# Building six of the thirty-two lag-matrix chunks on chip (ScalarE exponentials plus a GpSimd diagonal correction) instead of loading them by DMA, with moved weight loads

A Trainium2 kernel in raw Bass, reviewed for correctness before it was run.

## The reference

~~~python
import numpy as np
import jax
import jax.numpy as jnp
def _softmax(x, axis=-1):
    return jax.nn.softmax(x, axis=axis)
def _gelu(x):
    return jax.nn.gelu(x, approximate=True)
def _silu(x):
    return jax.nn.silu(x)
def _sigmoid(x):
    return jax.nn.sigmoid(x)
def _layernorm(x, axis=-1, eps=1e-05):
    m = jnp.mean(x, axis=axis, keepdims=True)
    v = jnp.var(x, axis=axis, keepdims=True)
    return (x - m) / jnp.sqrt(v + eps)
def _scatter_add(tgt, idx, src, axis=0):
    return tgt.at[idx].add(src)
def _segment_sum(src, seg, n):
    return jax.ops.segment_sum(src, seg, n)
kernel_name = 'mk_flamingo_gated_d1_seqx_r4_1289a8'
def setup_inputs(seed: int=0):
    np.random.seed(seed)
    _w = jnp.asarray
    def _rec_inputs():
        import jax
        import jax.numpy as jnp
        _rk = jax.random.key(seed)
        x = -0.0003929 + 0.9999 * jax.random.normal(jax.random.fold_in(_rk, 1), (32, 128, 256), jnp.float32)
        _lenS = 128 - jax.random.randint(jax.random.fold_in(_rk, 7), (32,), 0, max(1, 128 // 4) + 1, jnp.int32)
        _lenS2 = 128 - jax.random.randint(jax.random.fold_in(_rk, 8), (32,), 0, max(1, 128 // 4) + 1, jnp.int32)
        _ctx_1024P = jax.random.normal(jax.random.fold_in(_rk, 11), (32, 16, 256), jnp.float32)
        _ctx_1024c = jax.random.dirichlet(jax.random.fold_in(_rk, 511), 0.3 * jnp.ones((16,), jnp.float32), (32, 128))
        _ctx_1024t = jnp.einsum('bsk,bkd->bsd', _ctx_1024c, _ctx_1024P)
        _ctx_1024t = _ctx_1024t * jax.lax.rsqrt(jnp.mean(jnp.square(_ctx_1024t)) + 1e-12) * 0.953939
        ctx_1024 = 2.81802e-05 + 1.00001 * (_ctx_1024t + 0.3 * jax.random.normal(jax.random.fold_in(_rk, 611), (32, 128, 256), jnp.float32))
        _g = jax.random.normal(jax.random.fold_in(_rk, 9001), (2, 1), jnp.float32)
        _g = jnp.sign(_g) * jnp.maximum(jnp.abs(_g), 1.0) + (_g == 0) * 1.0
        g_xattn = _g[0]
        g_ffn = _g[1]
        return (x, ctx_1024, g_xattn, g_ffn)
    x, ctx_1024, g_xattn, g_ffn = _rec_inputs()
    def _L0_xattn_setup():
        import jax, jax.numpy as jnp
        import numpy as np
        B_SZ, T_LEN, C_DIM = (4, 1024, 256)
        def _wkv_scan(ek, v, ew):
            def step(carry, xt):
                A, Bd = carry
                ekt, vt = xt
                out = (A, Bd)
                A2 = ew * A + ekt * vt
                B2 = ew * Bd + ekt
                return ((A2, B2), out)
            init = (jnp.zeros_like(ek[:, 0]), jnp.zeros_like(ek[:, 0]))
            xs = (jnp.moveaxis(ek, 1, 0), jnp.moveaxis(v, 1, 0))
            _, (A, Bd) = jax.lax.scan(step, init, xs)
            return (jnp.moveaxis(A, 0, 1), jnp.moveaxis(Bd, 0, 1))
        def _birwkv(r, k, v, w, u):
            wc = w.reshape(-1)
            uc = u.reshape(-1)
            ew = jnp.exp(wc)
            ek = jnp.exp(k)
            Af, Bf = _wkv_scan(ek, v, ew)
            Ab, Bb = _wkv_scan(ek[:, ::-1], v[:, ::-1], ew)
            Ab = Ab[:, ::-1]
            Bb = Bb[:, ::-1]
            cur = jnp.exp(uc + k)
            wkv = (Af + Ab + cur * v) / (Bf + Bb + cur)
            return jax.nn.sigmoid(r) * wkv
        key = jax.random.key(seed)
        k1, k2, k3, k4, k5 = jax.random.split(key, 5)
        r = jax.random.normal(k1, (B_SZ, T_LEN, C_DIM), dtype=jnp.float32)
        k = jax.random.normal(k2, (B_SZ, T_LEN, C_DIM), dtype=jnp.float32)
        v = jax.random.normal(k3, (B_SZ, T_LEN, C_DIM), dtype=jnp.float32)
        w = -(0.3 + jax.random.uniform(k4, (1, 1, C_DIM), dtype=jnp.float32))
        u = jax.random.normal(k5, (1, 1, C_DIM), dtype=jnp.float32) * 0.1
        return {'r': r, 'k': k, 'v': v, 'w': w, 'u': u}
    _L0_xattn_all = _L0_xattn_setup()
    _L0_xattn_in = {k: v for k, v in _L0_xattn_all.items() if k in ('w', 'u')}
    del _L0_xattn_all
    def _L0_ffn_setup():
        import jax, jax.numpy as jnp
        import numpy as np
        QMAX = 127.0
        def _ste_round(v):
            return v + jax.lax.stop_gradient(jnp.round(v) - v)
        def _act_fake_quant(x, clip_factor):
            scale = jax.nn.sigmoid(clip_factor) * jnp.max(jnp.abs(x)) / QMAX
            return jnp.clip(_ste_round(x / scale), -QMAX - 1.0, QMAX) * scale
        def _weight_fake_quant(w):
            scale = jnp.max(jnp.abs(w), axis=1, keepdims=True) / QMAX
            return jnp.clip(_ste_round(w / scale), -QMAX - 1.0, QMAX) * scale
        key = jax.random.key(seed)
        k1, k2, k3, k4 = jax.random.split(key, 4)
        B, S, H, I = (8, 2048, 256, 704)
        return {'x': jax.random.normal(k1, (B, S, H), dtype=jnp.float32), 'clip_x': jnp.full((1,), 4.0, dtype=jnp.float32), 'clip_down': jnp.full((1,), 4.0, dtype=jnp.float32), 'w_gate': jax.random.normal(k2, (I, H), dtype=jnp.float32) * 0.02, 'w_up': jax.random.normal(k3, (I, H), dtype=jnp.float32) * 0.02, 'w_down': jax.random.normal(k4, (H, I), dtype=jnp.float32) * 0.02}
    _L0_ffn_all = _L0_ffn_setup()
    _L0_ffn_in = {k: v for k, v in _L0_ffn_all.items() if k in ('clip_x', 'clip_down', 'w_gate', 'w_up', 'w_down')}
    del _L0_ffn_all
    return {'x': x, 'ctx_1024': ctx_1024, 'g_xattn': g_xattn, 'g_ffn': g_ffn, 'L0_xattn_w': _L0_xattn_in['w'], 'L0_xattn_u': _L0_xattn_in['u'], 'L0_ffn_clip_x': _L0_ffn_in['clip_x'], 'L0_ffn_clip_down': _L0_ffn_in['clip_down'], 'L0_ffn_w_gate': _L0_ffn_in['w_gate'], 'L0_ffn_w_up': _L0_ffn_in['w_up'], 'L0_ffn_w_down': _L0_ffn_in['w_down']}
def reference(x, ctx_1024, g_xattn, g_ffn, L0_xattn_w, L0_xattn_u, L0_ffn_clip_x, L0_ffn_clip_down, L0_ffn_w_gate, L0_ffn_w_up, L0_ffn_w_down):
    import jax
    import jax.numpy as jnp
    def _L0_xattn_ref(r, k, v, w, u):
        import jax, jax.numpy as jnp
        import numpy as np
        B_SZ, T_LEN, C_DIM = (4, 1024, 256)
        def _wkv_scan(ek, v, ew):
            def step(carry, xt):
                A, Bd = carry
                ekt, vt = xt
                out = (A, Bd)
                A2 = ew * A + ekt * vt
                B2 = ew * Bd + ekt
                return ((A2, B2), out)
            init = (jnp.zeros_like(ek[:, 0]), jnp.zeros_like(ek[:, 0]))
            xs = (jnp.moveaxis(ek, 1, 0), jnp.moveaxis(v, 1, 0))
            _, (A, Bd) = jax.lax.scan(step, init, xs)
            return (jnp.moveaxis(A, 0, 1), jnp.moveaxis(Bd, 0, 1))
        def _birwkv(r, k, v, w, u):
            wc = w.reshape(-1)
            uc = u.reshape(-1)
            ew = jnp.exp(wc)
            ek = jnp.exp(k)
            Af, Bf = _wkv_scan(ek, v, ew)
            Ab, Bb = _wkv_scan(ek[:, ::-1], v[:, ::-1], ew)
            Ab = Ab[:, ::-1]
            Bb = Bb[:, ::-1]
            cur = jnp.exp(uc + k)
            wkv = (Af + Ab + cur * v) / (Bf + Bb + cur)
            return jax.nn.sigmoid(r) * wkv
        return _birwkv(r, k, v, w, u)
    def _L0_ffn_ref(x, clip_x, clip_down, w_gate, w_up, w_down):
        import jax, jax.numpy as jnp
        import numpy as np
        QMAX = 127.0
        def _ste_round(v):
            return v + jax.lax.stop_gradient(jnp.round(v) - v)
        def _act_fake_quant(x, clip_factor):
            scale = jax.nn.sigmoid(clip_factor) * jnp.max(jnp.abs(x)) / QMAX
            return jnp.clip(_ste_round(x / scale), -QMAX - 1.0, QMAX) * scale
        def _weight_fake_quant(w):
            scale = jnp.max(jnp.abs(w), axis=1, keepdims=True) / QMAX
            return jnp.clip(_ste_round(w / scale), -QMAX - 1.0, QMAX) * scale
        xq = _act_fake_quant(x, clip_x[0])
        gate = jnp.einsum('bsh,ih->bsi', xq, _weight_fake_quant(w_gate))
        up = jnp.einsum('bsh,ih->bsi', xq, _weight_fake_quant(w_up))
        h = _act_fake_quant(jax.nn.silu(gate) * up, clip_down[0])
        return jnp.einsum('bsi,hi->bsh', h, _weight_fake_quant(w_down))
    x = x + jnp.tanh(g_xattn[0]) * _L0_xattn_ref(_layernorm(x, axis=-1), ctx_1024, ctx_1024, L0_xattn_w, L0_xattn_u)
    x = x + jnp.tanh(g_ffn[0]) * _L0_ffn_ref(_layernorm(x, axis=-1), L0_ffn_clip_x, L0_ffn_clip_down, L0_ffn_w_gate, L0_ffn_w_up, L0_ffn_w_down)
    return x
_drawn_inputs = setup_inputs
def setup_inputs(seed=0):
    import zlib
    import numpy as np
    out = dict(_drawn_inputs(seed))
    spreads = {}
    factors = {'L0_xattn_u': 8.0}
    for name, (base, spread) in spreads.items():
        noise = np.random.default_rng([zlib.crc32(name.encode()), seed]).standard_normal(out[name].shape)
        drawn = base * np.exp(spread * noise) if base else spread * noise
        out[name] = jnp.asarray(drawn.astype(out[name].dtype))
    for name, factor in factors.items():
        out[name] = (out[name] * factor).astype(out[name].dtype)
    return out
~~~

## The kernel before

This version passed the check below.

Parts that the change does not touch are left out, as marked.

~~~python
from contextlib import ExitStack
import concourse.bass as bass
from concourse import mybir
ALU = mybir.AluOpType
ACT = mybir.ActivationFunctionType
AX = mybir.AxisListType
F32 = mybir.dt.float32
BF16 = mybir.dt.bfloat16
I8 = mybir.dt.int8
P = 128
QMAX = 127.0
EPS = 1e-5
def wait(engine, semaphore, value):
    if isinstance(value, int) and value <= 0:
        return
    engine.wait_ge(semaphore, value)
def gated_rwkv_ffn(nc, x, ctx_kv, g_xattn, g_ffn, w, u, clip_x, clip_down, w_gate, w_up, w_down, out):
    SEQS, T, C = x.shape
    I = w_gate.shape[0]
    CH = C // P
    GS = 4
    GROUPS = SEQS // GS
    UNIT = GS * T
    GC = GS * C
    TOK = SEQS * T
    KI = I // P
    IR = I - KI * P
    KA = KI + 1
    BT = 1024
    BLOCKS = TOK // BT
    HB = KI * BT + BT // 2
    CK = 8
    CHUNKS = C // CK
    PAIRS = CHUNKS // 2
    CG = C // P
    LAGS = 2 * T - 1
    SLOTS = 6
    BANKS = 6
    HALF = CK * SEQS
    assert T == P and IR == P // 2 and UNIT == 512 and CH == 2 and 2 * HALF == 512 and CG == 2
    with ExitStack() as stack:
        def sb(name, shape, dt=F32):
            return stack.enter_context(nc.sbuf_tensor(name, shape, dt))
        def sem(name):
            return stack.enter_context(nc.semaphore(name))
        x_all = sb("x_all", [P, SEQS * C])
        z_t = sb("z_t", [P, CH, TOK])
        xq = sb("xq", [P, 2, 2, CH, 512], BF16)
        wgT = sb("wgT", [P, CH, KA * P], BF16)
        wuT = sb("wuT", [P, CH, KA * P], BF16)
        wdT = sb("wdT", [P, KA, C], BF16)
        w_scale = sb("w_scale", [P, 2, KA])
        ident = sb("ident", [P, P])
        ident_b = sb("ident_b", [P, P], BF16)
        ones = sb("ones", [P, P])
        flip = sb("flip", [P, P])
        small = sb("small", [P, 64])
        peaks = sb("peaks", [P, GROUPS])
        h_peaks = sb("h_peaks", [P, BLOCKS * KA])
        down_row = sb("down_row", [P, 2, C])
        silu_out = sb("silu_out", [P, 2, BT])
        up_out = sb("up_out", [P, BT])
        hidden = sb("hidden", [P, BLOCKS * HB])
        h8_space = sb("h8_space", [P, 2 * HB // 4])
        WC = KA * C
        w_int = sb("w_int", [P, WC], I8)
        w_intb = sb("w_intb", [P, WC], BF16)
        ekp = hidden[:, 0:2 * SEQS * C]
        ek, pk = [ekp.rearrange("p (c q b) -> p q c b", q=2, b=SEQS)[:, q, :, :] for q in range(2)]
        at = 2 * SEQS * C
        ring = [hidden[:, at + i * GC:at + (i + 1) * GC] for i in range(SLOTS)]
        assert at + SLOTS * GC <= BLOCKS * HB and CK * T == GC
        def lag_tile(j):
            return ring[(GROUPS + j) % SLOTS].rearrange("p (g t) -> p g t", t=T)
        z_all = hidden[:, 0:SEQS * C]
        z_flat = z_t[:, :, :].rearrange("p h n -> p (h n)")
        ez = z_flat.rearrange("p (b c) -> p b c", c=C)
        late = silu_out[:, :, :].rearrange("p s n -> p (s n)")
        den = h8_space[:, WC:WC + 2 * 512].rearrange("p (s n) -> p s n", s=2)
        rden = late[:, 0:2 * 512].rearrange("p (s n) -> p s n", s=2)
        mixed = late[:, 2 * 512:4 * 512].rearrange("p (s c b) -> p s c b", s=2, b=SEQS)
        lnd = up_out[:, 0:512]
        lag_w = up_out[:, 512:512 + CG * LAGS].rearrange("p (i j) -> p i j", i=CG)
        lag_row = down_row[:, :, :].rearrange("p j c -> p (j c)")[:, 0:LAGS]
        xq_flat = xq[:, :, :, :, :].rearrange("p a b c d -> p (a b c d)").bitcast(F32)
        w_nat = [xq_flat[:, 0:WC], h8_space[:, 0:WC], xq_flat[:, 0:WC]]
        x8 = hidden[:, (BLOCKS - 1) * HB:(BLOCKS - 1) * HB + TOK // 2].bitcast(I8).rearrange("p (g h n) -> p g h n", h=CH, n=512)
        xq_late = [z_flat[:, i * TOK:i * TOK + BT].bitcast(BF16).rearrange("p (j h n) -> p j h n", h=CH, n=512)
                   for i in range(2)]
        def whole_x(b):
            return xq[:, b, :, :, :] if b < 2 else xq_late[b - 2]
        hq = z_flat[:, 0:HB].bitcast(BF16).rearrange("p (s n) -> p s n", s=2)
        ffn = [tile.rearrange("p (s n) -> p s n", s=4) for tile in (z_flat[:, HB:HB + 4 * 512], late)]
        h8 = h8_space[:, :].bitcast(I8).rearrange("p (s n) -> p s n", s=2)
        silu_even = [silu_out[:, 0, :], h8_space[:, 0:BT]]
        up_even = [up_out[:, :], h8_space[:, BT:2 * BT]]
        lag_dram = nc.dram_tensor("lag_w", [P, CG * LAGS], F32, kind="Internal")
        ps = stack.enter_context(nc.psum_tensor("ps", [P, 8, 512], F32))
        TURN = 6
        def z_bank(g):
            return (2, 6, 0)[g % 3]
        def pieces(b):
# ... lines 103 to 106 left out
        EVEN = (KA + 1) // 2
        ODD = KA // 2
        SUMS = TOK // (2 * T)
# ... lines 110 to 117 left out
        S = {n: small[:, i:i + 1] for i, n in enumerate(names)}
# ... lines 119 to 122 left out
        w_inv = sb("w_inv", [P, 2, KA])
        down_diag = sb("down_diag", [P, CH, P])
        mix_scale = sb("mix_scale", [P, 2, KA])
        bn1 = sb("bn1", [P, GS, 6])
        mv1 = sb("mv1", [P, SEQS, 2])
        ve1 = sb("ve1", [P, GS])
        rs1 = sb("rs1", [P, GS])
        nr1 = sb("nr1", [P, SEQS])
        mr1 = sb("mr1", [P, SEQS])
        bn2 = sb("bn2", [P, SEQS, 2, 6])
        mv2 = sb("mv2", [P, SEQS, 2])
        ve2 = sb("ve2", [P, GS])
        rs2 = sb("rs2", [P, SEQS])
        nr2 = sb("nr2", [P, SEQS])
        mr2 = sb("mr2", [P, SEQS])
        consts = sb("consts", [P, 3, GS])
        s = {n: sem(n) for n in (
            "gate_in", "up_in", "down_in", "g_x_in", "g_f_in", "clx_in", "cld_in", "w_in", "u_in",
            "ones_set", "ident_set", "flip_set", "lags_set", "lag_done", "lag_stored",
            "tanh_done", "clips_done", "prep",
            "w_rec", "w_quant", "w_cast", "w_turned", "w_stored",
            "ctx_back", "ek_done", "pk_done", "ab_done", "den_done", "ln_done", "rden_done", "mix_done", "x1_done",
            "bn1_done", "mv1_done", "ve1_done", "rs1_done", "sc1_done",  "ez_done",
            "bn2_done", "mv2_done", "ve2_done", "rs2_done", "sc2_done", "z_done", "z_last", "zT", "z_kept", "peak_done",
            "top_done", "topT",
            "scale_x", "x8_done", "xq_done", "xq_cast", "gate_done", "up_done", "silu_done", "up_kept", "h_even", "h_odd",
            "hpeak_done", "h_top_done", "h_topT", "row_ps",
            "h8_done", "hq_done", "down_done", "ffn_done", "sum_done", "dve_sum_done", "out_done")}
        x_in = [sem(f"x_in{g}") for g in range(GROUPS)]
        ring_in = [sem(f"ring_in{i}") for i in range(SLOTS)]
        weights_in = s["gate_in"], s["up_in"], s["down_in"]
        block = stack.enter_context(nc.Block())
        x_v = x.rearrange("b t c -> t b c")
        ctx_v = ctx_kv.rearrange("b t c -> t b c")
        out_v = out.rearrange("b t c -> t b c")
        def seqs(tile, first, n):
            return tile[:, first * C:(first + n) * C].rearrange("p (b c) -> p b c", c=C)
        def half_bank(j, q):
            return ps[:, j % BANKS, :].rearrange("p (c q b) -> p q c b", q=2, b=SEQS)[:, q, :, :]
        @block.sync
        def _(sp):
# ... lines 164 to 166 left out
            def load_ctx(g):
                if g >= SLOTS:
                    sp.wait_ge(s["ctx_back"], g - SLOTS + 1)
                sp.dma_start(ring[g % SLOTS].rearrange("p (b c) -> p b c", c=C),
                             ctx_v[:, g * GS:(g + 1) * GS, :]).then_inc(ring_in[g % SLOTS], 16)
            def load_x(g):
                sp.dma_start(seqs(x_all, g * GS, GS), x_v[:, g * GS:(g + 1) * GS, :]).then_inc(x_in[g], 16)
            def load_lags(j):
                before = GROUPS + j - SLOTS
                if before < GROUPS:
                    sp.wait_ge(s["ctx_back"], before + 1)
                else:
                    sp.wait_ge(s["ab_done"], before - GROUPS + 1)
                src = bass.AP(lag_dram, j * CK * LAGS, [[1, P], [LAGS, CK], [1, T]])
                sp.dma_start(lag_tile(j), src).then_inc(ring_in[(GROUPS + j) % SLOTS], 16)
            def load_weights(m):
                if m < 2:
                    src = (w_gate, w_up)[m]
                    rows = w_nat[m].rearrange("p (k c) -> p k c", c=C)
                    sp.dma_start(rows[:, 0:KI, :],
                                 src[0:KI * P, :].rearrange("(k p) c -> p k c", p=P)).then_inc(weights_in[m], 16)
                    for half in range(2):
                        sp.dma_start(rows[half * IR:(half + 1) * IR, KI, :],
                                     src[KI * P:I, :]).then_inc(weights_in[m], 16)
                else:
                    down, src = w_nat[m].rearrange("p (h i) -> p h i", h=CH), w_down.rearrange("(h p) i -> p h i", p=P)
                    sp.wait_ge(s["w_quant"], 1)
                    sp.dma_start(down[:, :, 0:I], src).then_inc(weights_in[m], 16)
                    sp.dma_start(down[:, :, I:KA * P], src[:, :, KI * P:I]).then_inc(weights_in[m], 16)
            with nc.allow_non_contiguous_dma("256 values, once"):
                sp.dma_start(wu[:, 0:CG], w.rearrange("a b (p i) -> p (a b i)", i=CG)).then_inc(s["w_in"], 16)
                sp.dma_start(wu[:, CG:2 * CG], u.rearrange("a b (p i) -> p (a b i)", i=CG)).then_inc(s["u_in"], 16)
            load_values("g_x", g_xattn)
            for g in range(GROUPS):
                load_x(g)
            for g in range(GROUPS):
                load_ctx(g)
            sp.wait_ge(s["lag_stored"], 16)
            for j in range(CHUNKS):
                load_lags(j)
                if j == 5:
                    load_weights(0)
                if j == 9:
                    load_weights(1)
                if j == 18:
                    load_weights(2)
                if j == 20:
                    load_values("g_f", g_ffn)
                    load_values("clx", clip_x)
                    load_values("cld", clip_down)
            for n in range(SUMS):
                if n in dve_sums:
                    sp.wait_ge(s["dve_sum_done"], dve_sums.index(n) + 1)
                else:
                    sp.wait_ge(s["sum_done"], pool_sums.index(n) + 1)
                sp.dma_start(out_v[:, 2 * n:2 * n + 2, :], seqs(x_all, 2 * n, 2)).then_inc(s["out_done"], 16)
            sp.wait_ge(s["out_done"], 16 * SUMS)
        @block.gpsimd
        def _(pool):
            nc.gpsimd.iota(lag_row[:, 0:T], [[-1, T]], base=T - 2, channel_multiplier=0,
                           allow_small_or_imprecise_dtypes=True).then_inc(s["lags_set"], 1)
            nc.gpsimd.iota(lag_row[:, T:LAGS], [[1, T - 1]], base=0, channel_multiplier=0,
                           allow_small_or_imprecise_dtypes=True).then_inc(s["lags_set"], 1)
            nc.gpsimd.memset(ones[:, :], 1.0).then_inc(s["ones_set"], 1)
            for i, value in enumerate((-0.5, EPS, -1.0)):
                nc.gpsimd.memset(consts[:, i, :], value).then_inc(s["ones_set"], 1)
            pool.wait_ge(s["ones_set"], 4)
            nc.gpsimd.affine_select(out=ident[:, :], in_=ones[:, :], compare_op=ALU.is_equal, fill=0.0, base=0,
                                    pattern=[[-1, P]], channel_multiplier=1).then_inc(s["ident_set"], 1)
            pool.wait_ge(s["ident_set"], 1)
            nc.gpsimd.tensor_copy(ident_b[:, :], ident[:, :]).then_inc(s["ident_set"], 1)
            pool.wait_ge(s["ident_set"], 2)
            nc.gpsimd.affine_select(out=flip[:, :], in_=ones[:, :], compare_op=ALU.is_equal, fill=0.0, base=1 - P,
                                    pattern=[[1, P]], channel_multiplier=1).then_inc(s["flip_set"], 1)
            def rstd1(g):
                pool.wait_ge(s["mv1_done"], g + 1)
                mean, var = mv1[:, g * GS:(g + 1) * GS, 0], mv1[:, g * GS:(g + 1) * GS, 1]
                nr, mr = nr1[:, g * GS:(g + 1) * GS], mr1[:, g * GS:(g + 1) * GS]
                nc.gpsimd.tensor_tensor(ve1[:, :], var, consts[:, 1, :], ALU.add).then_inc(s["ve1_done"], 1)
                pool.wait_ge(s["ve1_done"], g + 1)
                nc.gpsimd.tensor_tensor(rs1[:, :], ve1[:, :], consts[:, 0, :], ALU.pow).then_inc(s["rs1_done"], 1)
                pool.wait_ge(s["rs1_done"], g + 1)
                nc.gpsimd.tensor_tensor(nr, rs1[:, :], consts[:, 2, :], ALU.mult)
                nc.gpsimd.tensor_tensor(mr, rs1[:, :], mean, ALU.mult).then_inc(s["sc1_done"], 1)
            def rstd2(g):
                pool.wait_ge(s["mv2_done"], g + 1)
                mean, var = mv2[:, g * GS:(g + 1) * GS, 0], mv2[:, g * GS:(g + 1) * GS, 1]
                rs, nr, mr = [t[:, g * GS:(g + 1) * GS] for t in (rs2, nr2, mr2)]
                nc.gpsimd.tensor_tensor(ve2[:, :], var, consts[:, 1, :], ALU.add).then_inc(s["ve2_done"], 1)
                pool.wait_ge(s["ve2_done"], g + 1)
                nc.gpsimd.tensor_tensor(rs, ve2[:, :], consts[:, 0, :], ALU.pow).then_inc(s["rs2_done"], 1)
                pool.wait_ge(s["rs2_done"], 2 * g + 1)
                nc.gpsimd.tensor_tensor(nr, rs, consts[:, 2, :], ALU.mult).then_inc(s["rs2_done"], 1)
                pool.wait_ge(s["rs2_done"], 2 * g + 2)
                nc.gpsimd.tensor_tensor(mr, nr, mean, ALU.mult).then_inc(s["sc2_done"], 1)
            def residual(m):
                pool.wait_ge(s["mix_done"], 2 * m + 2)
                xs = x_all[:, :].rearrange("p (b c) -> p b c", c=C)[:, :, 2 * m * CK:2 * (m + 1) * CK]
                nc.gpsimd.tensor_tensor(xs, xs, mixed[:, m % 2, :, :].rearrange("p c b -> p b c"),
                                        ALU.add).then_inc(s["x1_done"], 1)
            for g in range(GROUPS):
                rstd1(g)
            for m in range(PAIRS):
                residual(m)
            def normalise_last(g):
                n = g * GS + GS - 1
                pool.wait_ge(s["sc2_done"], g + 1)
                nc.gpsimd.tensor_scalar(z_all[:, n * C:(n + 1) * C], x_all[:, n * C:(n + 1) * C], rs2[:, n:n + 1],
                                        mr2[:, n:n + 1], ALU.mult, ALU.add).then_inc(s["z_last"], 1)
            rstd2(0)
            for g in range(GROUPS):
                if g + 1 < GROUPS:
                    rstd2(g + 1)
                normalise_last(g)
            for n in range(2, GROUPS):
                pool.wait_ge(s["x8_done"], n + 1)
                nc.gpsimd.tensor_copy(whole_x(n // 2)[:, n % 2, :, :], x8[:, n, :, :]).then_inc(s["xq_cast"], 1)
            with pool.Fori(0, BLOCKS // 2) as pair:
                b = 2 * pair
                for i in range(2 * EVEN):
                    half, k = i // EVEN, 2 * (i % EVEN)
                    pool.wait_ge(s["silu_done"], KA * (b + half) + k + 3)
                    pool.wait_ge(s["up_kept"], EVEN * (b + 1) + i + 1)
                    nc.gpsimd.tensor_tensor(hidden[:, bass.ds((b + half) * HB + k * BT, BT)], silu_even[i % 2],
                                            up_even[i % 2], ALU.mult).then_inc(s["h_even"], 1)
            for n in pool_sums:
                pool.wait_ge(s["ffn_done"], n + 1)
                xs = x_all[:, n * 2 * C:(n + 1) * 2 * C]
                nc.gpsimd.tensor_tensor(xs, xs, ffn[n // 4 % 2][:, n % 4, :], ALU.add).then_inc(s["sum_done"], 1)
        @block.scalar
        def _(act):
# ... lines 298 to 300 left out
            def lag_weights():
                act.wait_ge(s["lags_set"], 2)
                act.wait_ge(s["w_in"], 16)
                for i in range(CG):
                    nc.scalar.activation(lag_w[:, i, :], lag_row, ACT.Exp, scale=wu[:, i:i + 1]) \
                        .then_inc(s["lag_done"], 1)
                act.wait_ge(s["u_in"], 16)
                act.wait_ge(s["lag_done"], CG)
                nc.scalar.activation(lag_w[:, :, T - 1], wu[:, CG:2 * CG], ACT.Exp).then_inc(s["lag_done"], 1)
                act.wait_ge(s["lag_done"], CG + 1)
                act.dma_start(lag_dram[:, :], lag_w.rearrange("p i j -> p (i j)")).then_inc(s["lag_stored"], 16)
            def exp_k(g):
                act.wait_ge(s["ctx_back"], g + 1)
                nc.scalar.activation(group(ek, g), turned(g).rearrange("p (b c) -> p c b", c=C), ACT.Exp).then_inc(s["ek_done"], 1)
            def exp_z(g):
                act.wait_ge(s["sc1_done"], g + 1)
                xs = seqs(x_all[:, :], g * GS, GS)
                for i in range(GS):
                    n = g * GS + i
                    last = nc.scalar.activation(ez[:, n, :], xs[:, i, :], ACT.Exp,
                                                scale=nr1[:, n:n + 1], bias=mr1[:, n:n + 1])
                last.then_inc(s["ez_done"], 1)
            def reciprocal(m):
                act.wait_ge(s["den_done"], 2 * m + 2)
                wait(act, s["rden_done"], m)
                nc.scalar.activation(lnd, den[:, m % 2, :], ACT.Ln).then_inc(s["ln_done"], 1)
                act.wait_ge(s["ln_done"], m + 1)
                wait(act, s["mix_done"], 2 * m - 2)
                nc.scalar.activation(rden[:, m % 2, :], lnd, ACT.Exp, scale=-1.0).then_inc(s["rden_done"], 1)
            def normalise(g):
                act.wait_ge(s["sc2_done"], g + 1)
                xs = seqs(x_all[:, :], g * GS, GS)
                for i in range(GS - 1):
                    n = g * GS + i
                    last = nc.scalar.activation(z_all[:, n * C:(n + 1) * C], xs[:, i, :], ACT.Identity,
                                                scale=rs2[:, n:n + 1], bias=mr2[:, n:n + 1])
                last.then_inc(s["z_done"], 1)
            def keep_z(g):
                act.wait_ge(s["zT"], g + 1)
                nc.scalar.activation(z_t[:, :, g * UNIT:(g + 1) * UNIT], ps[:, z_bank(g):z_bank(g) + 2, :],
                                     ACT.Copy).then_inc(s["z_kept"], 1)
            def quantise_weights(m):
                act.wait_ge(s["w_rec"], m + 1)
                cols, parts, inverse = (C, KA, w_inv[:, m, :]) if m < 2 else (KA * P, CH, down_inv)
                for i in range(parts):
                    last = nc.scalar.activation(w_int[:, i * cols:(i + 1) * cols], w_nat[m][:, i * cols:(i + 1) * cols],
                                                ACT.Copy, scale=inverse[:, i:i + 1])
                last.then_inc(s["w_quant"], 1)
            def cast_weights(m):
                act.wait_ge(s["w_quant"], m + 1)
                wait(act, s["w_turned"], m)
                nc.scalar.activation(w_intb[:, :], w_int[:, :], ACT.Copy).then_inc(s["w_cast"], 1)
            def keep_weights(m):
# ... lines 354 to 359 left out
            def exp_clips():
                act.wait_ge(s["clx_in"], 16)
                nc.scalar.activation(S["sgx"], S["clx"], ACT.Exp, scale=-1.0).then_inc(s["clips_done"], 1)
                act.wait_ge(s["cld_in"], 16)
                nc.scalar.activation(S["sgd"], S["cld"], ACT.Exp, scale=-1.0).then_inc(s["clips_done"], 1)
            def tanh_ffn():
                nc.scalar.preload_act_table(ACT.Silu)
                act.wait_ge(s["g_f_in"], 16)
                nc.scalar.activation(S["tanh_f"], S["g_f"], ACT.Tanh).then_inc(s["tanh_done"], 1)
            lag_weights()
            for g in range(5):
                exp_z(g)
            exp_k(0)
            exp_z(5)
            exp_k(1)
            exp_k(2)
            exp_z(6)
            for g in range(3, GROUPS):
                exp_k(g)
            exp_z(7)
            act.wait_ge(s["lag_stored"], 16)
            for m in range(PAIRS):
                reciprocal(m)
                if m == 4:
                    quantise_weights(0)
                    cast_weights(0)
                if m == 8:
                    keep_weights(0)
                    quantise_weights(1)
                    cast_weights(1)
                if m == 11:
                    keep_weights(1)
                    quantise_weights(2)
                    cast_weights(2)
                if m == 14:
                    keep_weights(2)
                if m == 12:
                    exp_clips()
            tanh_ffn()
            normalise(0)
            for g in range(1, GROUPS):
                normalise(g)
# ... lines 402 to 408 left out
            for b in range(BLOCKS):
                for k in range(KA):
# ... lines 411 to 417 left out
                    if k % 2 == 0:
                        wait(act, s["h_even"], even - 1)
                    else:
                        wait(act, s["h_odd"], ODD * (b + 1) + k // 2)
                    nc.scalar.activation(silu_out[:, 1, 0:cols] if k % 2 else silu_even[even % 2], banks[0],
                                         ACT.Silu, scale=mix_scale[:, 0, k:k + 1]).then_inc(s["silu_done"], 1)
                    if k % 2 == 0:
                        act.wait_ge(s["up_done"], KA * b + k + 1)
                        nc.scalar.activation(up_even[even % 2], banks[1], ACT.Copy,
                                             scale=mix_scale[:, 1, k:k + 1]).then_inc(s["up_kept"], 1)
            for b in range(BLOCKS):
                for k, end in pieces(b):
                    act.wait_ge(s["h8_done"], piece(b, k))
                    if k == 0:
                        wait(act, s["down_done"], 4 * (b - 1))
                    cols = slice(k * BT, min(end * BT, HB))
                    nc.scalar.activation(hq[:, b % 2, cols], h8[:, b % 2, cols], ACT.Copy).then_inc(s["hq_done"], 1)
        @block.vector
        def _(dve):
# ... lines 437 to 452 left out
            def stats1(g):
# ... lines 454 to 460 left out
                for i in range(GS):
                    last = nc.vector.bn_aggr(mv1[:, g * GS + i, :], bn1[:, i, :])
                last.then_inc(s["mv1_done"], 1)
            def stats2(n, h):
                return nc.vector.bn_stats(bn2[:, n, h, :], x_all[:, n * C + h * P:n * C + (h + 1) * P])
            def early_stats(first, n):
                dve.wait_ge(s["x1_done"], PAIRS // 2)
                for i in range(first, first + n):
                    stats2(i, 0)
            def late_stats(g):
                dve.wait_ge(s["x1_done"], PAIRS)
                for i in range(GS):
                    last = stats2(g * GS + i, 1)
                last.then_inc(s["bn2_done"], 1)
                dve.wait_ge(s["bn2_done"], g + 1)
                for i in range(GS):
                    last = nc.vector.bn_aggr(mv2[:, g * GS + i, :], bn2[:, g * GS + i, :, :].rearrange("p h n -> p (h n)"))
                last.then_inc(s["mv2_done"], 1)
            def denominator(j):
                dve.wait_ge(s["ab_done"], j + 1)
                if j == 0:
                    dve.wait_ge(s["ez_done"], GROUPS)
                m, i = j // 2, j % 2
                if i == 0:
                    wait(dve, s["ln_done"], m - 1)
                nc.vector.scalar_tensor_tensor(den[:, m % 2, i * HALF:(i + 1) * HALF].rearrange("p (c b) -> p c b", b=SEQS),
                                               ez[:, :, j * CK:(j + 1) * CK].rearrange("p b c -> p c b"), 1.0, half_bank(j, 0),
                                               ALU.add, ALU.mult).then_inc(s["den_done"], 1)
            def mix(j):
                m, i = j // 2, j % 2
                dve.wait_ge(s["rden_done"], m + 1)
                if i == 0:
                    wait(dve, s["x1_done"], m - 1)
                nc.vector.scalar_tensor_tensor(mixed[:, m % 2, i * CK:(i + 1) * CK, :], half_bank(j, 1), S["tanh_x"],
                                               rden[:, m % 2, i * HALF:(i + 1) * HALF].rearrange("p (c b) -> p c b", b=SEQS),
                                               ALU.mult, ALU.mult).then_inc(s["mix_done"], 1)
            def peak_z(g):
                dve.wait_ge(s["z_done"], g + 1)
                dve.wait_ge(s["z_last"], g + 1)
                nc.vector.tensor_reduce(peaks[:, g:g + 1], z_all[:, g * GC:(g + 1) * GC], AX.X, ALU.max,
                                        apply_absolute_value=True).then_inc(s["peak_done"], 1)
            def sigmoid_clips():
                dve.wait_ge(s["clips_done"], 2)
                for n in ("sgx", "sgd"):
                    link(nc.vector.tensor_scalar(S[n], S[n], 1.0, None, ALU.add))
                    link(nc.vector.reciprocal(S[n], S[n]))
            def down_diagonals():
                for h in range(CH):
                    link(nc.vector.tensor_scalar(down_diag[:, h, :], ident[:, :], down_scale[:, h:h + 1], None,
                                                 ALU.mult))
            for g in range(GROUPS):
                stats1(g)
            for g in range(GROUPS):
                product(g)
            dve.wait_ge(s["tanh_done"], 1)
            denominator(0)
            denominator(1)
            done = 0
            for m in range(PAIRS):
                if m + 1 < PAIRS:
                    denominator(2 * m + 2)
                mix(2 * m)
                if m + 1 < PAIRS:
                    denominator(2 * m + 3)
                mix(2 * m + 1)
                if m == 3:
                    weight_scales(0)
                if m == 6:
                    weight_scales(1)
                if m == 9:
                    weight_scales(2)
                    dve.wait_ge(s["ident_set"], 2)
                    down_diagonals()
                if m == 13:
# ... lines 535 to 544 left out
            for g in range(GROUPS - 3, GROUPS):
                peak_z(g)
            def global_peak(tile, prefix, quotient, scale, inverse):
                nc.vector.tensor_reduce(S["top"], tile, AX.X, ALU.max,
                                        apply_absolute_value=True).then_inc(s[prefix + "_done"], 1)
                dve.wait_ge(s[prefix + "T"], 1)
                link(nc.vector.tensor_reduce(top_all, ps[:, 4, 0:P], AX.X, ALU.max))
                link(nc.vector.tensor_scalar(scale, top_all, quotient, 1.0 / QMAX, ALU.mult, ALU.mult))
                link(nc.vector.reciprocal(inverse, scale))
            dve.wait_ge(s["peak_done"], GROUPS)
            global_peak(peaks[:, :], "top", S["sgx"], S["s_x"], S["inv_x"])
            nc.vector.sem_inc(s["h_odd"], ODD)
            def quantise_x(n):
                dve.wait_ge(s["z_kept"], n + 1)
                nc.vector.tensor_scalar(x8[:, n, :, :], z_t[:, :, n * 512:(n + 1) * 512], S["inv_x"], None,
                                        ALU.mult).then_inc(s["x8_done"], 1)
            quantise_x(0)
            quantise_x(1)
            nc.vector.tensor_scalar(mix_scale[:, :, :], w_scale[:, :, :], S["s_x"], None, ALU.mult).then_inc(s["scale_x"], 1)
            dve.wait_ge(s["scale_x"], 1)
            for n in range(2, GROUPS):
# ... lines 566 to 598 left out
            def quantise_h(b):
                for k, end in pieces(b):
                    if k == 0:
                        wait(dve, s["hq_done"], piece(b - 2, KA - 1) if b >= 2 else 0)
                    last = min(end * BT, HB)
                    nc.vector.tensor_scalar(h8[:, b % 2, k * BT:last], hidden[:, b * HB + k * BT:b * HB + last],
                                            S["inv_h"], None, ALU.mult).then_inc(s["h8_done"], 1)
            quantise_h(0)
            dve.wait_ge(s["tanh_done"], 2)
# ... lines 608 to 612 left out
            for b in range(BLOCKS):
                if b + 2 < BLOCKS:
                    quantise_h(b + 2)
                for i in range(4):
                    n = 4 * b + i
                    dve.wait_ge(s["down_done"], n + 1)
                    wait(dve, s["sum_done"], n - 7)
                    nc.vector.tensor_tensor(ffn[b % 2][:, i, :].rearrange("p (j c) -> p j c", c=C),
                                            ps[:, 4 * (b % 2) + i, :].rearrange("p (j c) -> p j c", c=C),
                                            down_row[:, :, :], ALU.mult).then_inc(s["ffn_done"], 1)
                for n in [n for n in dve_sums if n // 4 == b]:
                    dve.wait_ge(s["ffn_done"], n + 1)
                    xs = x_all[:, n * 2 * C:(n + 1) * 2 * C]
                    nc.vector.tensor_tensor(xs, xs, ffn[b % 2][:, n % 4, :], ALU.add).then_inc(s["dve_sum_done"], 1)
        @block.tensor
        def _(pe):
            def reverse(g):
                pe.wait_ge(ring_in[g % SLOTS], 16 * (g // SLOTS + 1))
                wait(pe, s["pk_done"], g - 2)
                for i in range(2):
                    half = slice(i * GC // 2, (i + 1) * GC // 2)
                    last = nc.tensor.matmul(turned(g)[:, half], flip[:, :], ring[g % SLOTS][:, half], start=True, stop=True)
                last.then_inc(s["ctx_back"], 1)
            def accumulate(j):
                n = GROUPS + j
                pe.wait_ge(ring_in[n % SLOTS], 16 * (n // SLOTS + 1))
                if j == 0:
                    pe.wait_ge(s["pk_done"], GROUPS)
                wait(pe, s["mix_done"], j - BANKS + 1)
                for c in range(CK):
                    end = min(c + 2, CK)
                    last = nc.tensor.matmul(ps[:, j % BANKS, c * 2 * SEQS:end * 2 * SEQS], lag_tile(j)[:, c, :],
                                            ekp[:, (j * CK + c) * 2 * SEQS:(j * CK + end) * 2 * SEQS], start=True, stop=True)
                last.then_inc(s["ab_done"], 1)
            def turn_weights(m):
                pe.wait_ge(s["w_cast"], m + 1)
                wait(pe, s["w_stored"], m)
                for h in range(CH):
                    bank = ps[:, TURN + h, 0:KA * P // 2].bitcast(BF16)
                    for k in range(KA):
                        at_ = k * C + h * P if m < 2 else (h * KA + k) * P
                        last = nc.tensor.transpose(bank[:, k * P:(k + 1) * P], w_intb[:, at_:at_ + P], ident_b[:, :])
                last.then_inc(s["w_turned"], 1)
            def turn_z(g):
                pe.wait_ge(s["z_done"], g + 1)
                pe.wait_ge(s["z_last"], g + 1)
                if g == 1:
                    pe.wait_ge(s["w_stored"], 3)
                wait(pe, s["z_kept"], g - 2)
                for h in range(CH):
                    for i in range(GS):
                        n = g * GS + i
                        last = nc.tensor.transpose(ps[:, z_bank(g) + h, i * T:(i + 1) * T],
                                                   z_all[:, n * C + h * P:n * C + (h + 1) * P], ident[:, :])
                last.then_inc(s["zT"], 1)
            pe.wait_ge(s["flip_set"], 1)
            for g in range(GROUPS):
                reverse(g)
# ... lines 671 to 676 left out
            def every_partition(prefix):
                pe.wait_ge(s[prefix + "_done"], 1)
                nc.tensor.transpose(ps[:, 4, 0:P], S["top"].broadcast_to([P, P]),
                                    ident[:, :]).then_inc(s[prefix + "T"], 1)
            every_partition("top")
            pe.sem_inc(s["up_kept"], EVEN)
            pe.sem_inc(s["silu_done"], 2)
            pe.wait_ge(s["z_kept"], GROUPS - 1)
            def gate_up(b):
                for k in range(KA):
                    for m, wT in ((0, wgT), (1, wuT)):
                        if m == 0:
                            pe.wait_ge(s["silu_done"], KA * b + k + 1)
                        elif k % 2 == 0:
                            pe.wait_ge(s["up_kept"], EVEN * (b + 1) + k // 2)
# ... lines 692 to 734 left out
_INS = ['x', 'ctx_1024', 'g_xattn', 'g_ffn', 'L0_xattn_w', 'L0_xattn_u', 'L0_ffn_clip_x', 'L0_ffn_clip_down',
        'L0_ffn_w_gate', 'L0_ffn_w_up', 'L0_ffn_w_down']
def kernel(**inputs):
# ... lines 738 to 743 left out
    for name in _INS:
        a = _np.ascontiguousarray(inputs[name])
        arrays[f"in_{name}"] = a
        args.append(nc.dram_tensor(f"in_{name}", a.shape, _mybir.dt.from_np(a.dtype), kind="ExternalInput").ap())
    out = nc.dram_tensor("out_0", arrays["in_x"].shape, _mybir.dt.float32, kind="ExternalOutput").ap()
# ... lines 749 to 752 left out
~~~

## The change

The bidirectional WKV step multiplies each channel by a 128×128 Toeplitz matrix that is read back from a DRAM table. To relieve the DMA queue, chunks 10, 14, 18, 22, 26 and 30 are built in their ring slots. ScalarE writes `exp(w·max(|p+t-127|-1, 0))` for eight channels, and GpSimd adds `flip·(exp(u)-1)` so that the diagonal becomes `exp(u)`. Ring semaphore targets now count only real loads, TensorE waits on a new `made` count for built chunks, and the first two weight loads move to later chunks.

~~~diff
--- before.py
+++ after.py
@@ -34,8 +34,9 @@
     PAIRS = CHUNKS // 2
     CG = C // P
     LAGS = 2 * T - 1
     SLOTS = 6
+    MADE = 10, 14, 18, 22, 26, 30
     BANKS = 6
     HALF = CK * SEQS
     assert T == P and IR == P // 2 and UNIT == 512 and CH == 2 and 2 * HALF == 512 and CG == 2
     with ExitStack() as stack:
@@ -63,14 +64,18 @@
         hidden = sb("hidden", [P, BLOCKS * HB])
         h8_space = sb("h8_space", [P, 2 * HB // 4])
         WC = KA * C
         w_int = sb("w_int", [P, WC], I8)
+        own = sb("own", [P, CK // 2 * T])
         w_intb = sb("w_intb", [P, WC], BF16)
         ekp = hidden[:, 0:2 * SEQS * C]
         ek, pk = [ekp.rearrange("p (c q b) -> p q c b", q=2, b=SEQS)[:, q, :, :] for q in range(2)]
         at = 2 * SEQS * C
+        xq_spare = xq[:, :, :, :, :].rearrange("p a b c d -> p (a b c d)").bitcast(F32)[:, WC:WC + 2 * C]
         ring = [hidden[:, at + i * GC:at + (i + 1) * GC] for i in range(SLOTS)]
         assert at + SLOTS * GC <= BLOCKS * HB and CK * T == GC
+        def loads_to(n):
+            return len([i for i in range(n % SLOTS, n + 1, SLOTS) if i - GROUPS not in MADE])
         def lag_tile(j):
             return ring[(GROUPS + j) % SLOTS].rearrange("p (g t) -> p g t", t=T)
         z_all = hidden[:, 0:SEQS * C]
         z_flat = z_t[:, :, :].rearrange("p h n -> p (h n)")
@@ -80,8 +85,13 @@
         rden = late[:, 0:2 * 512].rearrange("p (s n) -> p s n", s=2)
         mixed = late[:, 2 * 512:4 * 512].rearrange("p (s c b) -> p s c b", s=2, b=SEQS)
         lnd = up_out[:, 0:512]
         lag_w = up_out[:, 512:512 + CG * LAGS].rearrange("p (i j) -> p i j", i=CG)
+        flat_row = down_row[:, :, :].rearrange("p j c -> p (j c)")
+        lag_abs = flat_row[:, C:C + T]
+        w_all = xq_spare[:, 0:C]
+        u_all = xq_spare[:, C:2 * C]
+        own_parts = [up_out[:, 512:1024], own[:, :]]
         lag_row = down_row[:, :, :].rearrange("p j c -> p (j c)")[:, 0:LAGS]
         xq_flat = xq[:, :, :, :, :].rearrange("p a b c d -> p (a b c d)").bitcast(F32)
         w_nat = [xq_flat[:, 0:WC], h8_space[:, 0:WC], xq_flat[:, 0:WC]]
         x8 = hidden[:, (BLOCKS - 1) * HB:(BLOCKS - 1) * HB + TOK // 2].bitcast(I8).rearrange("p (g h n) -> p g h n", h=CH, n=512)
@@ -137,9 +147,9 @@
         mr2 = sb("mr2", [P, SEQS])
         consts = sb("consts", [P, 3, GS])
         s = {n: sem(n) for n in (
             "gate_in", "up_in", "down_in", "g_x_in", "g_f_in", "clx_in", "cld_in", "w_in", "u_in",
-            "ones_set", "ident_set", "flip_set", "lags_set", "lag_done", "lag_stored",
+            "ones_set", "ident_set", "flip_set", "lags_set", "lag_done", "lag_stored", "lag_abs_set", "lag_abs_done", "w_all_in", "u_all_in", "u_all_done", "own_done", "made_exp", "made",
             "tanh_done", "clips_done", "prep",
             "w_rec", "w_quant", "w_cast", "w_turned", "w_stored",
             "ctx_back", "ek_done", "pk_done", "ab_done", "den_done", "ln_done", "rden_done", "mix_done", "x1_done",
             "bn1_done", "mv1_done", "ve1_done", "rs1_done", "sc1_done",  "ez_done",
@@ -200,14 +210,17 @@
             for g in range(GROUPS):
                 load_x(g)
             for g in range(GROUPS):
                 load_ctx(g)
+            sp.dma_start(w_all, w.rearrange("a b c -> (a b) c").broadcast_to([P, C])).then_inc(s["w_all_in"], 16)
+            sp.dma_start(u_all, u.rearrange("a b c -> (a b) c").broadcast_to([P, C])).then_inc(s["u_all_in"], 16)
             sp.wait_ge(s["lag_stored"], 16)
             for j in range(CHUNKS):
-                load_lags(j)
-                if j == 5:
+                if j not in MADE:
+                    load_lags(j)
+                if j == 7:
                     load_weights(0)
-                if j == 9:
+                if j == 12:
                     load_weights(1)
                 if j == 18:
                     load_weights(2)
                 if j == 20:
@@ -258,17 +271,45 @@
                 pool.wait_ge(s["rs2_done"], 2 * g + 1)
                 nc.gpsimd.tensor_tensor(nr, rs, consts[:, 2, :], ALU.mult).then_inc(s["rs2_done"], 1)
                 pool.wait_ge(s["rs2_done"], 2 * g + 2)
                 nc.gpsimd.tensor_tensor(mr, nr, mean, ALU.mult).then_inc(s["sc2_done"], 1)
+            def own_weights(i):
+                j = MADE[i]
+                pool.wait_ge(s["u_all_done"], 2)
+                wait(pool, s["made"], 2 * i)
+                for h in range(2):
+                    first = j * CK + h * CK // 2
+                    nc.gpsimd.tensor_tensor(own_parts[h].rearrange("p (g t) -> p g t", t=T),
+                                            flip[:, :].rearrange("p (o t) -> p o t", o=1).broadcast_to([P, CK // 2, T]),
+                                            u_all[:, first:first + CK // 2].rearrange("p (g o) -> p g o", o=1)
+                                            .broadcast_to([P, CK // 2, T]), ALU.mult).then_inc(s["own_done"], 1)
+            def add_own(i):
+                for h in range(2):
+                    pool.wait_ge(s["made_exp"], 2 * i + h + 1)
+                    pool.wait_ge(s["own_done"], 2 * i + h + 1)
+                    part = lag_tile(MADE[i])[:, h * CK // 2:(h + 1) * CK // 2, :]
+                    nc.gpsimd.tensor_tensor(part, part, own_parts[h].rearrange("p (g t) -> p g t", t=T),
+                                            ALU.add).then_inc(s["made"], 1)
             def residual(m):
                 pool.wait_ge(s["mix_done"], 2 * m + 2)
                 xs = x_all[:, :].rearrange("p (b c) -> p b c", c=C)[:, :, 2 * m * CK:2 * (m + 1) * CK]
                 nc.gpsimd.tensor_tensor(xs, xs, mixed[:, m % 2, :, :].rearrange("p c b -> p b c"),
                                         ALU.add).then_inc(s["x1_done"], 1)
             for g in range(GROUPS):
                 rstd1(g)
+            pool.wait_ge(s["lag_stored"], 16)
+            nc.gpsimd.iota(lag_abs, [[1, T]], base=1 - T, channel_multiplier=1,
+                           allow_small_or_imprecise_dtypes=True).then_inc(s["lag_abs_set"], 1)
+            pool.wait_ge(s["u_all_done"], 1)
+            nc.gpsimd.tensor_scalar(u_all, u_all, -1.0, 1.0, ALU.add, ALU.mult).then_inc(s["u_all_done"], 1)
+            own_weights(0)
             for m in range(PAIRS):
                 residual(m)
+                j = 2 * (m + 1) + 6
+                if j in MADE:
+                    add_own(MADE.index(j))
+                    if j != MADE[-1]:
+                        own_weights(MADE.index(j) + 1)
             def normalise_last(g):
                 n = g * GS + GS - 1
                 pool.wait_ge(s["sc2_done"], g + 1)
                 nc.gpsimd.tensor_scalar(z_all[:, n * C:(n + 1) * C], x_all[:, n * C:(n + 1) * C], rs2[:, n:n + 1],
@@ -376,11 +417,27 @@
             exp_z(6)
             for g in range(3, GROUPS):
                 exp_k(g)
             exp_z(7)
+            act.wait_ge(s["lag_abs_set"], 1)
+            nc.scalar.activation(lag_abs, lag_abs, ACT.Abs).then_inc(s["lag_abs_set"], 1)
+            act.wait_ge(s["u_all_in"], 16)
+            nc.scalar.activation(u_all, u_all, ACT.Exp).then_inc(s["u_all_done"], 1)
+            act.wait_ge(s["w_all_in"], 16)
             act.wait_ge(s["lag_stored"], 16)
+            def make_lags(i):
+                j = MADE[i]
+                act.wait_ge(s["lag_abs_done"], 1)
+                act.wait_ge(s["ab_done"], j - SLOTS + 1)
+                for c in range(CK):
+                    n = j * CK + c
+                    last = nc.scalar.activation(lag_tile(j)[:, c, :], lag_abs, ACT.Exp, scale=w_all[:, n:n + 1])
+                    if c % (CK // 2) == CK // 2 - 1:
+                        last.then_inc(s["made_exp"], 1)
             for m in range(PAIRS):
                 reciprocal(m)
+                if 2 * m + 6 in MADE:
+                    make_lags(MADE.index(2 * m + 6))
                 if m == 4:
                     quantise_weights(0)
                     cast_weights(0)
                 if m == 8:
@@ -512,8 +569,10 @@
                 stats1(g)
             for g in range(GROUPS):
                 product(g)
             dve.wait_ge(s["tanh_done"], 1)
+            dve.wait_ge(s["lag_abs_set"], 2)
+            nc.vector.tensor_scalar(lag_abs, lag_abs, -1.0, 0.0, ALU.add, ALU.max).then_inc(s["lag_abs_done"], 1)
             denominator(0)
             denominator(1)
             done = 0
             for m in range(PAIRS):
@@ -634,9 +693,12 @@
                     last = nc.tensor.matmul(turned(g)[:, half], flip[:, :], ring[g % SLOTS][:, half], start=True, stop=True)
                 last.then_inc(s["ctx_back"], 1)
             def accumulate(j):
                 n = GROUPS + j
-                pe.wait_ge(ring_in[n % SLOTS], 16 * (n // SLOTS + 1))
+                if j in MADE:
+                    pe.wait_ge(s["made"], 2 * MADE.index(j) + 2)
+                else:
+                    pe.wait_ge(ring_in[n % SLOTS], 16 * loads_to(n))
                 if j == 0:
                     pe.wait_ge(s["pk_done"], GROUPS)
                 wait(pe, s["mix_done"], j - BANKS + 1)
                 for c in range(CK):
~~~

## The check

The check is the build for the chip, then a run in the instruction-level simulator with its race detector on. The run must end, and the outputs must be finite and agree with the reference within bounds. The ways it can end:

A. it passes
B. a data race: two accesses to the same memory (SBUF, PSUM or DRAM) that nothing orders, a PSUM bank conflict among them
C. a semaphore race: a wait that different increments can meet, or an increment or clear that is not ordered with a wait and can change what the wait sees
D. deadlock or hang: instructions wait on each other for ever, whether the build finds the cycle, the simulator stops, or the run times out
E. NaN or inf turns up in an output or on the way
F. wrong values: finite, but they differ from the reference by more than the check allows
G. a read of memory that was never written or still holds another tile's data, or an access out of bounds
H. the build refuses the kernel: no space, an operand or instruction that the hardware rules do not allow, or a check of the builder such as low-precision accumulation
I. the chip stops the program with an error

## The review, before the run

**Values.** `lag_abs` starts as `p+t-127`. ScalarE takes Abs, then VectorE applies add -1 and max 0. The exponential is therefore 1 where p+t=127 and `exp(w(|d|-1))` elsewhere. `flip` is 1 exactly where p+t=127, so the sum there is `exp(u)`, matching the DMA table. Channel `j*CK+c` indexes `w_all` and `u_all` in the order `lag_dram` uses.

**Ring slots.** Chunk j uses slot (8+j)%6, and the built chunks fall in slots 0, 4 and 2. `act.wait_ge(s["ab_done"], j - SLOTS + 1)` holds the writes until chunk j-6 has been multiplied. After `reciprocal(m)` with j=2m+6, `den_done` ≥ 2m+2 already implies this. The next load into the slot, `load_lags(j+6)`, waits `ab_done` ≥ j+1.

**Ring counts.** `loads_to(n)` for j=16 (n=24) sees indices 0, 6, 12, 18, 24 and drops 18, so the target is 64. Four loads were issued, which agrees. `reverse` sees only context loads, so its formula still holds.

**made_exp, own_done, made.** Each rises by 2 per built chunk.
- `add_own(i)` waits 2i+h+1 on both `made_exp` and `own_done`.
- TensorE waits 2i+2 on `made`.
- `own_weights(i)` waits `made` ≥ 2i before overwriting the scratch.

**Shared counters.** `lag_abs_set` rises Pool then ScalarE. `u_all_done` rises ScalarE then Pool. In both, the second increment follows a wait on the first, so no wait can be met by the wrong one.

**Deadlock.** This deserves the closest trace.
- Pool runs `add_own` for j after `residual((j-8)/2)`. ScalarE builds j after `reciprocal((j-6)/2)`.
- For j=10, Pool stalls after `residual(1)`. `reciprocal(2)` needs `den_done` 6 and `mix_done` 2. VectorE reaches denominator 5 with no residual outstanding, so both arrive.
- In general `mix(2k)` needs `x1_done` k-1. Any `add_own` in front of that residual needs ScalarE only through iteration k-2, while `mix(2k)` already needs iteration k.
- `keep_weights(0)` at m=8 follows `make_lags` for chunk 22. With mixes limited to 18, TensorE could already get no further than chunk 23, so turning the weights cannot sit behind chunk 26. The same bound at m=11 is chunk 29, before chunk 30.
- SP stops in `load_weights(2)` after lag load 17 until `w_quant` 1, which ScalarE gives at m=4. That needs nothing later from SP.
- The moved loads follow lag loads 7 and 12, well before `weight_scales` at m=3 and m=6 can be starved.

**Aliases.**
- `xq_spare` is fp32 columns 1536–2047 of `xq`, past `w_nat[0]` and `w_nat[2]`. Its later writer is the Pool cast for n=3. Pool has by then waited on all `made_exp` and `own_done`.
- `lag_abs` is columns 256–383 of `down_row`; `lag_row` ends at 254. The late `down_row` write follows ScalarE's reads through the reciprocal chain.
- `own_parts[0]` covers `lag_w` in `up_out`. Pool first waits `lag_stored` 16. `lnd` is columns 0–511, so it is disjoint. The FFN writes follow through `made`, `ab_done` and `den_done`.

**Same-engine read of `flip`.** Pool never waits `flip_set` itself. The order runs `flip_set` → TensorE → `ctx_back` → ScalarE `exp_k` → `u_all_done` → Pool, so the affine_select is complete.

**Half-chunk handoff.** Only activations c=3 and c=7 increment `made_exp`. ScalarE is strict FIFO, and the passing code already signals on the last of a run.

**Space.** The visible tensors come to about 209.5 kB per partition, and `own` adds 2 KiB, giving about 211.5 kB. The Trainium skill's SBUF page puts usable space near 208 KiB (212,992 bytes). It fits with roughly 1.4 kB to spare, assuming the omitted lines only slice `small`.

**Legality.** GpSimd touches SBUF only. Broadcasts repeat sources, never destinations. The scratch and built tiles are fully written before they are read.

The least trusted places are the SBUF margin and the longer ScalarE–GpSimd–TensorE chain. Neither shows a break.

A 0.82, B 0.05, C 0.02, D 0.04, E 0.01, F 0.02, G 0.01, H 0.03, I 0.00

Forecast: A

## The result

The version passed the check.

## An earlier try

An earlier version of this change deadlocked:

~~~text
DeadlockException: Deadlock detected!
simulate(): machine quiescent with 45 timeline(s) still parked — deadlock:
  core 0 I-1079: parked on SemWait { wait: SyncWait { sync_type: semaphore, id: 132, ant_name: Some("ek_done"), wait_mode: sem_ge_imm, wait_value: Some(1), wait_reg: None }, receive_overhead_ns: 7 }
  core 0 I-1081: parked on DeviceAcquire { device: Engine { engine: DVE, component: WAIT_STAGE }, role: OTHER, parts: DeviceParts { mask: 65535, mode: 0 } }
  core 0 I-1083: parked on DeviceAcquire { device: Engine { engine: DVE, component: WAIT_STAGE }, role: OTHER, parts: DeviceParts { mask: 65535, mode: 0 } }
  core 0 I-1085: parked on DeviceAcquire { device: Engine { engine: DVE, component: WAIT_STAGE }, role: OTHER, parts: DeviceParts { mask: 65535, mode: 0 } }
  core 0 I-1087: parked on DeviceAcquire { device: Engine { engine: DVE, component: WAIT_STAGE }, role: OTHER, parts: DeviceParts { mask: 65535, mode: 0 } }
  core 0 I-1089: parked on DeviceAcquire { device: Engine { engine: DVE, component: WAIT_STAGE }, role: OTHER, parts: DeviceParts { mask: 65535, mode: 0 } }
[cut]
~~~

From that version to this one:

~~~diff
--- before.py
+++ after.py
@@ -266,23 +266,18 @@
                 mean, var = mv2[:, g * GS:(g + 1) * GS, 0], mv2[:, g * GS:(g + 1) * GS, 1]
                 rs, nr, mr = [t[:, g * GS:(g + 1) * GS] for t in (rs2, nr2, mr2)]
                 nc.gpsimd.tensor_tensor(ve2[:, :], var, consts[:, 1, :], ALU.add).then_inc(s["ve2_done"], 1)
                 pool.wait_ge(s["ve2_done"], g + 1)
                 nc.gpsimd.tensor_tensor(rs, ve2[:, :], consts[:, 0, :], ALU.pow).then_inc(s["rs2_done"], 1)
                 pool.wait_ge(s["rs2_done"], 2 * g + 1)
                 nc.gpsimd.tensor_tensor(nr, rs, consts[:, 2, :], ALU.mult).then_inc(s["rs2_done"], 1)
                 pool.wait_ge(s["rs2_done"], 2 * g + 2)
                 nc.gpsimd.tensor_tensor(mr, nr, mean, ALU.mult).then_inc(s["sc2_done"], 1)
-            pool.wait_ge(s["lag_stored"], 16)
-            nc.gpsimd.iota(lag_abs, [[1, T]], base=1 - T, channel_multiplier=1,
-                           allow_small_or_imprecise_dtypes=True).then_inc(s["lag_abs_set"], 1)
-            pool.wait_ge(s["u_all_done"], 1)
-            nc.gpsimd.tensor_scalar(u_all, u_all, -1.0, 1.0, ALU.add, ALU.mult).then_inc(s["u_all_done"], 1)
             def own_weights(i):
                 j = MADE[i]
                 pool.wait_ge(s["u_all_done"], 2)
                 wait(pool, s["made"], 2 * i)
                 for h in range(2):
                     first = j * CK + h * CK // 2
                     nc.gpsimd.tensor_tensor(own_parts[h].rearrange("p (g t) -> p g t", t=T),
                                             flip[:, :].rearrange("p (o t) -> p o t", o=1).broadcast_to([P, CK // 2, T]),
                                             u_all[:, first:first + CK // 2].rearrange("p (g o) -> p g o", o=1)
@@ -295,18 +290,23 @@
                     nc.gpsimd.tensor_tensor(part, part, own_parts[h].rearrange("p (g t) -> p g t", t=T),
                                             ALU.add).then_inc(s["made"], 1)
             def residual(m):
                 pool.wait_ge(s["mix_done"], 2 * m + 2)
                 xs = x_all[:, :].rearrange("p (b c) -> p b c", c=C)[:, :, 2 * m * CK:2 * (m + 1) * CK]
                 nc.gpsimd.tensor_tensor(xs, xs, mixed[:, m % 2, :, :].rearrange("p c b -> p b c"),
                                         ALU.add).then_inc(s["x1_done"], 1)
             for g in range(GROUPS):
                 rstd1(g)
+            pool.wait_ge(s["lag_stored"], 16)
+            nc.gpsimd.iota(lag_abs, [[1, T]], base=1 - T, channel_multiplier=1,
+                           allow_small_or_imprecise_dtypes=True).then_inc(s["lag_abs_set"], 1)
+            pool.wait_ge(s["u_all_done"], 1)
+            nc.gpsimd.tensor_scalar(u_all, u_all, -1.0, 1.0, ALU.add, ALU.mult).then_inc(s["u_all_done"], 1)
             own_weights(0)
             for m in range(PAIRS):
                 residual(m)
                 j = 2 * (m + 1) + 6
                 if j in MADE:
                     add_own(MADE.index(j))
                     if j != MADE[-1]:
                         own_weights(MADE.index(j) + 1)
             def normalise_last(g):
~~~

## Which parts matter

Each of these was run through the same check:

- the change without its part at lines 269 to 383 (from `for m in range(PAIRS):`) of the kernel before: deadlocked ("DeadlockException: Deadlock detected! / simulate(): machine quiescent with 52 timeline(s) still parked — deadlock: /   core 0 I-102: parked on SemWait { wait: SyncWait { sync_type: semaphore, id: 134, ant_name: Some("ab_done"), wait_mode: sem_ge_imm, wait_value: Some(7), wait_reg: None }, receive_overhead_ns: 0 }")
- the change without its part at lines 516 to 638 (from `denominator(0)`) of the kernel before: deadlocked ("DeadlockException: Deadlock detected! / simulate(): machine quiescent with 5 timeline(s) still parked — deadlock: /   core 0 I-111: parked on SemWait { wait: SyncWait { sync_type: semaphore, id: 134, ant_name: Some("ab_done"), wait_mode: sem_ge_imm, wait_value: Some(11), wait_reg: None }, receive_overhead_ns: 0 }")

## Why

**Start-up order of Pool and ScalarE.** ScalarE's code runs `exp_z(0)` right after `lag_weights()` and the exponential of `u_all` only after `exp_z(7)`. Every `exp_z(g)` starts with `act.wait_ge(s["sc1_done"], g + 1)`, and Pool's `rstd1(g)` gives `sc1_done`. In this version Pool runs all eight `rstd1` calls before `pool.wait_ge(s["u_all_done"], 1)`, so ScalarE can reach the increment.

The earlier try had that wait before `rstd1` in Pool's code. Pool then waited for `u_all_done`, whose increment lies after `exp_z(0)` on ScalarE, and ScalarE waited in `exp_z(0)` for `sc1_done`, whose increment lies after Pool's wait. `exp_k(0)` stands behind `exp_z(0)`, which fits the first parked wait: `ek_done`, value 1. The only change from that try moves these lines below `rstd1`.

**The distance table before VectorE.** VectorE waits `dve.wait_ge(s["lag_abs_set"], 2)` after its `product` loop and before `denominator(0)`. Pool's iota gives the first increment and ScalarE's Abs the second.

The run without lines 269 to 383 drops both increments, by line numbers, and keeps the wait. VectorE never mixes, and `accumulate(6)` needs `mix_done` 1, so `ab_done` stays at 6. `load_lags(12)` waits for 12 - 6 + 1 = 7, the value printed.

**Ring counts.** Chunk 10 has ring number 18, slot 0. `accumulate` waits `made` for it and `16 * loads_to(n)` for loaded chunks. Under the old formula it would want 16 * (18 // 6 + 1) = 64, while only ring numbers 0, 6 and 12 have been loaded, giving 48. The next load into the slot is `load_lags(16)`, which waits `ab_done` 16 - 6 + 1 = 11, given only by `accumulate(10)`.

The run without lines 516 to 638 deadlocked with that value 11. It also removed VectorE's `lag_abs_done` increment, so ScalarE's `make_lags` cannot proceed either. The run does not separate the two causes; each alone stops chunk 10.

**Position of `add_own`.** Chunk 10 is finished after `residual(1)`. If that call stood after `residual(4)`, Pool would need `mix_done` 10. `mix(8)` comes after `denominator(10)` on VectorE, which needs `ab_done` 11 and so chunk 10. That would deadlock (not run).

**Reuse of slots and scratch.** `make_lags` waits `ab_done` j - 5 before overwriting a slot, the count that covers chunk j - 6. `own_weights(i)` waits `made` 2i before rewriting `own_parts`. The passing run, with the race detector on, supports both; neither wait was removed by itself in a run.

**Values.** `flip` is 1 where p+t=127, and the built tile is 1 there. Adding `exp(u) - 1` gives `exp(u)`, and elsewhere the exponent is `w` times |d| - 1. A missing -1 on `u_all` would leave `exp(u) + 1` on the diagonal (not run).

**Not settled.** No run isolates the aliases in `xq_spare`, `lag_abs` and `own_parts[0]`, or the moved weight loads. The pass shows only that they hold together and that `own` fits in SBUF.

## On a chip

The pass gives no on-chip result or timing, so whether building six chunks is faster than loading them is open; no run shown bears on it. The built tiles depend on ScalarE's table exponential, whose shipped fit has a 400-ULP budget on the Trainium skill's page "ScalarE: Activation LUTs", so their accuracy on silicon is also unmeasured here.

## The review in hindsight

The forecast was right. The steps that decided it were the count of `loads_to` against the loads issued and the trace of `add_own` against `mix_done` and `x1_done`. The counts were worked with numbers and match the code.

There is one real gap. The deadlock trace takes its first stall at "For j=10, Pool stalls after `residual(1)`" and never places the start-up waits. On the shared counter `u_all_done` the review argues that "the second increment follows a wait on the first". That rules out a wait met by the wrong increment, but not a cycle.

The code to read was Pool's `pool.wait_ge(s["u_all_done"], 1)` against `rstd1`, and ScalarE's `exp_z(7)` against the exponential of `u_all`. In this version the order is sound, but the same lines above `rstd1` deadlocked in the earlier try, and the review's argument would have accepted both. VectorE's new wait on `lag_abs_set`, placed after `product`, also went without a deadlock check.

## What to carry to other kernels

When new waits go into an engine's instruction stream, list what that engine must still produce after each wait, and check that the engine giving the increment does not need any of it first. Moving five lines, the `u_all_done` wait among them, from before to after a producing loop was the whole difference between deadlock and pass here. When some DMA loads are replaced by on-chip work, recount every semaphore target that assumed one load per slot turn, and check that each new wait still gets every increment it counts.
